# A change to a kernel

A Trainium2 kernel in raw Bass. Each change is traced through the code before it is run; then its result is given, and at the end why.

## The inputs

From the reference program:

~~~python
kernel_name = 'mk_gnn_ffn_d1_gnn_r16_3cc95a'
~~~

The reference program's inputs, by name, type and shape:

~~~text
x: float32 [625, 768]
src: int32 [10000]
dst: int32 [10000]
L0_gnn_W1: float32 [768, 768]
L0_gnn_b1: float32 [768]
L0_gnn_W2: float32 [768, 768]
L0_gnn_b2: float32 [768]
L0_ffn_ln1_g: float32 [768]
L0_ffn_ln1_b: float32 [768]
L0_ffn_ln2_g: float32 [768]
L0_ffn_ln2_b: float32 [768]
L0_ffn_Wq: float32 [12, 768, 64]
L0_ffn_Wk: float32 [12, 768, 64]
L0_ffn_Wv: float32 [12, 768, 64]
L0_ffn_Wp: float32 [768, 768]
L0_ffn_bp: float32 [768]
L0_ffn_Wg: float32 [768, 8]
L0_ffn_W1: float32 [8, 768, 3072]
L0_ffn_b1: float32 [8, 3072]
L0_ffn_W2: float32 [8, 3072, 768]
L0_ffn_b2: float32 [8, 768]
~~~

## The kernel

This version passes the check below. Parts that the changes do not touch are left out, as marked.

~~~python
from contextlib import ExitStack
import concourse.bass as bass
from concourse import mybir
F32 = mybir.dt.float32
F32R = mybir.dt.float32r
BF16 = mybir.dt.bfloat16
F16 = mybir.dt.float16
I32 = mybir.dt.int32
U32 = mybir.dt.uint32
ALU = mybir.AluOpType
ACT = mybir.ActivationFunctionType
AX = mybir.AxisListType.X
N, D = 625, 768
NE = 10000
H, HS = 12, 64
E, DF = 8, 3072
EPS = 1e-5
P = 125
C = N // P
HALF = 314
NP = 2 * HALF
DC = D // 128
HB = D // 2
PAIRS = H // 2
# ... lines 25 to 30 left out
CAP = 128
K_OVER = N // CAP
TILES = E + K_OVER
CH = 3 * D
FCH = DF // (CH // DC)
FW = CH // DC
JW = FW // 128
SCH = 2 * FCH
AHEAD = 3
# ... lines 40 to 45 stand in the diff
GNN1, GNN2, WV, WQ, WK, WP = range(6)
FRONT = 12
PAIR_FRONT = {(0, 1): 8, (0, 3): 9, (1, 1): 10}
F_SLOTS, F_RAWS = 3, 2
F_SLOT = (0, 1, 2, 0, 1, 2, 0, 3, 1, 2, 0, 1)
E_SLOT = 2
# ... lines 52 to 56 left out
P1_BANK = (6, 0, 2, 6, 0)
FILL_BUSY = 8
STEPS = PAIRS * C
# ... lines 60 to 67 stand in the diff
def build(nc, x, src, dst, gW1, gb1, gW2, gb2, ln1_g, ln1_b, ln2_g, ln2_b,
          Wq, Wk, Wv, Wp, bp, Wg, W1, b1, W2, b2, out):
    ctx = ExitStack()
    with ctx:
        def sb(name, shape, dt, stack=ctx):
            return stack.enter_context(nc.sbuf_tensor(name, shape, dt))
        def sem(name):
            return ctx.enter_context(nc.semaphore(name))
# ... lines 76 to 87 left out
        ident = sb("ident", [128, 128], F32)
        cmask = sb("cmask", [P, (C - 1) * P + 126], F32)
        before = sb("before", [P, P], BF16)
        onesb = sb("onesb", [P, P], BF16)
        tri8 = sb("tri8", [P, E, E], F32)
        shift8 = sb("shift8", [P, E], F32)
        iota8 = sb("iota8", [P, E], F32)
        capk = sb("capk", [P, K_OVER], F32)
        lnT = sb("lnT", [128, 4 * DC], F32)
# ... lines 97 to 99 left out
        bc = [sb(f"bc{i}", [128, D], F32) for i in range(2)]
# ... lines 101 to 119 left out
        wtok = sb("wtok", [P, C], F32)
        eidx = sb("eidx", [P, C], I32)
# ... lines 122 to 125 left out
        raw = [sb(f"raw{i}", [128, CH], F32) for i in range(F_RAWS)]
        whi = [sb(f"whi{i}", [128, CH], F32R) for i in range(F_SLOTS - 1)]
        wlo = [sb(f"wlo{i}", [128, CH], F32R) for i in range(F_SLOTS - 1)]
# ... lines 129 to 135 left out
        RB = 7680
# ... lines 137 to 154 left out
        R2 = region("r2", RB,
# ... lines 156 to 160 left out
                    [("x2", [P, C, D], F32), ("base", [P, C, D], F32)])
        R3 = region("r3", RB,
                    [("xs", [P, C, D], F32), ("tmp", [P, 2, D], F32),
# ... lines 164 to 171 stand in the diff
        whi += [R0["whi3"]]
        wlo += [R0["wlo3"]]
        whi, wlo = ([t[(n + E_SLOT) % SLOTS] for n in range(SLOTS)] for t in (whi, wlo))
        S, ohs, ohd = R0["S"], R0["ohs"], R0["ohd"]
# ... lines 176 to 184 left out
        hs, hgf, hg = R0["hs"], R0["hgf"], (R0["hgh"], R0["hgl"])
# ... lines 186 to 190 left out
        x2, base = R2["x2"], R2["base"]
        xs, tmp, b1r = R3["xs"], R3["tmp"], R3["b1r"]
        aff = (R1["aff0"], R2["aff1"])
# ... lines 194 to 203 stand in the diff
        def wide(b, rows_):
            return ps[0:rows_, b:b + 2, 0:HB]
        def halves(t):
            return t.rearrange("p (a b) -> p a b", a=2)
# ... lines 208 to 213 stand in the diff
        def pT_part(t, u):
            return t[:, u // 2 % 2, 0:min(u // 2 % C + 1, 4), P * (u % 2):P * (u % 2 + 1)]
        def last_turned():
# ... lines 217 to 247 left out
        s_iota, s_const, s_pool = sem("columns_numbered"), sem("consts_made"), sem("pool_steps")
        s_raw = [sem(f"raw_in{i}") for i in range(RAWS)]
        s_fhi, s_flo = sem("front_hi"), sem("front_lo")
        s_var, s_root = sem("variances_made"), sem("roots_made")
        s_vec, s_act = sem("vector_steps"), sem("scalar_steps")
        s_oh, s_ohused = sem("onehots_made"), sem("onehots_used")
        s_cint = sem("counts_read")
        s_ones, s_big, s_bigs, s_bigi = (sem(n) for n in ("ones_made", "big_marked", "big_summed", "big_known"))
        s_S, s_deg, s_dinv, s_Shi, s_Slo = (sem(n) for n in ("adj_made", "deg_done", "dinv_made", "adj_hi", "adj_lo"))
        s_lsum, s_nmean, s_lsq = sem("rows_summed"), sem("means_made"), sem("squares_summed")
        s_xc, s_xtr, s_xTh, s_xTl, s_xb = sem("x_centred"), sem("x_turned"), sem("xT_hi"), sem("xT_lo"), sem("x_plus_b2")
        s_p1, s_hev, s_h0h, s_h0l = sem("x_transformed"), sem("h0_read"), sem("h0_hi"), sem("h0_lo")
        s_ag0 = sem("first_aggregated")
        s_misc, s_miscev = sem("vectors_turned"), sem("vectors_read")
        s_agg, s_aggh, s_aggl = sem("aggregated"), sem("agg_hi", ), sem("agg_lo")
        s_tb, s_xw, s_t, s_hh, s_hl = sem("hidden_biased"), sem("transformed"), sem("hidden_scaled"), sem("hidden_hi"), sem("hidden_lo")
        s_x1, s_xf, s_n1, s_xfb = sem("x1_made"), sem("xf_made"), sem("n1_made"), sem("xf_plus_bp")
        s_n1T, s_aff, s_hTh, s_hTl, s_pad = (sem(n) for n in ("n1_turned", "h_scaled", "hT_hi", "hT_lo", "hT_padded"))
        s_pj, s_pjh, s_pjl = sem("projected"), sem("projected_hi"), sem("projected_lo")
        s_sc, s_mx, s_ex, s_rs = (sem(n) for n in ("scores_done", "max_made", "exp_made", "sum_inverted"))
        s_nm = [sem(n) for n in ("long_rows_normed", "short_rows_normed")]
        s_tr5, s_trh5, s_trl5 = sem("last_keys_turned"), sem("last_keys_hi"), sem("last_keys_lo")
        s_tr, s_trh, s_trl, s_pv, s_pvh, s_pvl = (sem(n) for n in (
            "probs_turned", "probs_hi", "probs_lo", "heads_done", "heads_hi", "heads_lo"))
        s_wp, s_x2, s_base, s_n2, s_n2T, s_h2T, s_gate = (sem(n) for n in (
# ... lines 273 to 279 stand in the diff
        s_hidev, s_hidT, s_bia, s_hTh2, s_hTl2 = (sem(n) for n in (
            "hid_read", "hid_turned", "hid_biased", "hidT_hi", "hidT_lo"))
        s_yg = [sem(f"y_back{c}") for c in range(C)]
        s_ohe, s_ohT, s_ohl, s_yhalf, s_yh, s_yl, s_sel, s_yin = (sem(n) for n in (
            "last_expert_marked", "marks_turned", "marks_ready", "last_y_half", "last_y_hi", "last_y_lo", "last_y_spread",
            "other_y_added"))
        s_yev, s_yst, s_zt, s_fin, s_out = (sem(n) for n in ("y_read", "y_stored", "zeros_made", "out_made", "out_stored"))
        s_fin2, s_out2 = sem("overflow_out_made"), sem("overflow_out_stored")
# ... lines 288 to 329 left out
        def _(sp):
# ... lines 331 to 336 left out
            for n in range(FRONT):
                m, half = divmod(n, 2)
# ... lines 339 to 384 left out
        def _(g):
            step = Count(g, s_pool)
            gp = nc.gpsimd
# ... lines 388 to 390 left out
            gp.affine_select(out=ident[:, :], in_=ident[:, :], compare_op=ALU.not_equal, fill=1.0,
                             base=0, pattern=[[-1, 128]], channel_multiplier=1).then_inc(s_const, 1)
            gp.memset(onesb[:, :], 1.0).then_inc(s_const, 1)
            step(gp.memset(cmask[:, :], 0.0))
            gp.affine_select(out=cmask[:, (C - 1) * P:], in_=cmask[:, (C - 1) * P:], compare_op=ALU.is_ge, fill=-1e30,
                             base=0, pattern=[[-1, 126]], channel_multiplier=1).then_inc(s_const, 1)
            step(gp.memset(before[:, :], 1.0))
            gp.affine_select(out=before[:, :], in_=before[:, :], compare_op=ALU.is_gt, fill=0.0,
                             base=0, pattern=[[1, P]], channel_multiplier=-1).then_inc(s_const, 1)
# ... lines 400 to 402 left out
            gp.affine_select(out=tri8[:, :, :], in_=tri8[:, :, :], compare_op=ALU.is_gt, fill=0.0,
                             base=0, pattern=[[1, E], [-1, E]], channel_multiplier=0).then_inc(s_const, 1)
# ... lines 405 to 409 left out
            for i, a in enumerate((gb1, gb2)):
                g.dma_start(bc[i][:, :], row(a).broadcast_to((128, D))).then_inc(s_bc, 16)
            g.wait_ge(s_bc, 32)
            g.wait_ge(s_hl, C)
            for c in range(C):
                gp.tensor_tensor(xs[:, c, :], xs[:, c, :], bc[1][0:P, :], ALU.add).then_inc(s_xb, 1)
            g.wait_ge(s_xb, C)
            g.dma_start(bc[1][:, :], row(bp).broadcast_to((128, D))).then_inc(s_bp, 16)
            g.wait_ge(s_bp, 16)
            for c in range(C):
                g.wait_ge(s_n1, c + 1)
                gp.tensor_tensor(xf[:, c, :], xf[:, c, :], bc[1][0:P, :], ALU.add).then_inc(s_xfb, 1)
# ... lines 422 to 428 stand in the diff
                g.dma_start(xfb[r0:r1, :, :], tok(xf_d)[r0:r1, :, :]).then_inc(s_xfld, 16)
            g.wait_ge(s_xfld, 32)
            gp.memset(bc[0][:, :], 0.0).then_inc(s_zt, 1)
            g.wait_ge(s_zt, 1)
            for t in range(TILES + 1):
                g.dma_start(hs_d[t * CAP:(t + 1) * CAP, :], bc[0][0:CAP, :]).then_inc(s_zero, 16)
            for t in range(E, TILES + 1):
                g.dma_start(ys_d[t * CAP:(t + 1) * CAP, :], bc[0][0:CAP, :]).then_inc(s_zero, 16)
            g.dma_start(ys_d[0:CAP, :], bc[0][0:CAP, :]).then_inc(s_yst, 16)
            g.wait_ge(s_sc, 2 * STEPS)
            for c in range(C):
                g.wait_ge(s_x1st[c], 32)
# ... lines 441 to 458 stand in the diff
            def y_out(t):
                g.wait_ge(s_yev, 2 * t)
                g.dma_start(ys_d[bass.ds(t * CAP, CAP), :], ysb[0:CAP, :]).then_inc(s_yst, 16)
            def y_back(c, at):
                g.indirect_dma_start(out=x2[:, c, :], out_offset=None, in_=ys_d[:, :],
                                     in_offset=bass.IndirectOffsetOnAxis(ap=at[:, c:c + 1], axis=0)
                                     ).then_inc(s_yg[c], 16)
            g.wait_ge(s_scat, 16 * C)
            next_in(0)
# ... lines 468 to 474 stand in the diff
            for c in range(C):
                y_back(c, slot1)
            for c in range(C):
                g.wait_ge(s_yg[c], 16)
            n_over = g.value_load(over[0:1, 0:1], min_val=0, max_val=K_OVER)
            with g.If(n_over > 0):
# ... lines 481 to 485 left out
                g.wait_ge(s_yin, C)
# ... lines 487 to 491 left out
        def _(a):
            act = nc.scalar
            def hi(out_, in_, s, func=ACT.Copy):
                act.activation(out_, in_, func).then_inc(s, 1)
            roots = [0]
            def root_of(n=1):
                roots[0] += 1
                a.wait_ge(s_var, roots[0])
                act.activation(root[:, 0:n], var[:, 0:n], ACT.Sqrt).then_inc(s_root, 1)
# ... lines 501 to 572 left out
            def h_turned(c):
# ... lines 574 to 576 left out
                for m in range(DC):
                    act.activation(aff[c % 2][:, m, :], blocks(2 * (c % 2), 128, DC, P)[:, m, :], ACT.Identity,
                                   scale=lnT[:, m:m + 1], bias=lnT[:, DC + m:DC + m + 1]).then_inc(s_aff, 1)
# ... lines 580 to 614 left out
            def split_hi(n, t):
                if isinstance(t, int) and n < SLOTS:
                    a.wait_ge(*USED[WK if n == 0 else WP])
                else:
                    a.wait_ge(s_used, SCH * t + n + 1 - SLOTS)
                a.wait_ge(s_raw[n % RAWS], (SCH // RAWS * 16) * t + FULL[n % RAWS] + 16 * (n // RAWS + 1))
                hi(whi[n % SLOTS][:, :], raw[n % RAWS][:, :], s_mhi)
            def exponent(u):
                n = score_cols(u)
                a.wait_ge(s_mx, u + 1)
                act.activation(pr[:, u % PRS, 0:n], pr[:, u % PRS, 0:n], ACT.Exp, bias=negmax[:, u % 4, :],
                               scale=-1.0, accum_out=ssum[:, u // 2 % 2, u % 2:u % 2 + 1]).then_inc(s_ex, 1)
            def normed(u):
                n = (u // 2 % C + 1) * P
                a.wait_ge(s_rs, u // 2 + 1)
                act.activation(pr[:, u % PRS, 0:n], pr[:, u % PRS, 0:n], ACT.Copy,
                               scale=rsum[:, u // 2 % 2, u % 2:u % 2 + 1]).then_inc(s_nm[1], 1)
# ... lines 632 to 655 left out
            def h2_turned(c):
                a.wait_ge(s_n2T, c + 1)
                for m in range(DC):
                    act.activation(h2T[:, m, c * P:(c + 1) * P], blocks(0, 128, DC, P)[:, m, :], ACT.Identity,
# ... lines 660 to 673 stand in the diff
                a.wait_ge(s_hgT, n_in)
                for m in part:
                    act.activation(hgf[:, m, :], blocks(6, 128, DC, CAP)[:, m, :], ACT.Identity,
                                   scale=lnT[:, 2 * DC + m:2 * DC + m + 1],
                                   bias=lnT[:, 3 * DC + m:3 * DC + m + 1]).then_inc(s_hga, 1)
# ... lines 679 to 687 stand in the diff
                act.activation(ysb[0:CAP, 0:HB], ps[0:CAP, 4, 0:HB], ACT.Copy).then_inc(s_yev, 1)
            def tile(t, first=False):
                for k in range(SCH):
                    if k == 0 and not first:
# ... lines 692 to 698 stand in the diff
                        if k >= 3:
                            a.wait_ge(s_hidT, FCH * t + k - 2)
                        act.activation(hid[0:CAP, (k - 1) % 2, :], ps[0:CAP, (k - 1) % 2, 0:FW], ACT.Copy
                                       ).then_inc(s_hidev, 1)
                    if 2 <= k <= FCH + 1:
                        a.wait_ge(s_bia, FCH * t + k - 1)
# ... lines 705 to 724 stand in the diff
            a.wait_ge(s_route, 1)
            n_over = a.value_load(over[0:1, 0:1], min_val=0, max_val=K_OVER)
            with a.If(n_over > 0):
# ... lines 728 to 732 left out
        def _(d):
            dve = nc.vector
            step = Count(d, s_vec)
            def lo(out_, in_, hi_, s, relu=False):
                if relu:
                    dve.scalar_tensor_tensor(out_, in_, 0.0, hi_, ALU.max, ALU.subtract).then_inc(s, 1)
                else:
                    dve.tensor_tensor(out_, in_, hi_, ALU.subtract).then_inc(s, 1)
# ... lines 741 to 790 left out
            for i in range(EC):
# ... lines 792 to 800 left out
                if i == FIRST_COUNTS_AT:
# ... lines 802 to 804 left out
                    for c in range(C):
                        last = dve.tensor_tensor(S[:, c, c * P:(c + 1) * P], S[:, c, c * P:(c + 1) * P],
# ... lines 807 to 932 left out
            for i in range(STEPS + 3):
# ... lines 934 to 938 left out
                if i < STEPS:
                    d.wait_ge(s_ex, 2 * i + 2)
                    dve.reciprocal(rsum[:, i % 2, :], ssum[:, i % 2, :]).then_inc(s_rs, 1)
# ... lines 942 to 950 left out
                if 2 <= i < STEPS + 2:
                    heads_out(i - 2)
            d.wait_ge(s_pv, STEPS)
            def split_lo(n, t):
# ... lines 955 to 1019 stand in the diff
            step(dve.scalar_tensor_tensor(ovend, ovb, 1.0 / CAP, nov, ALU.mult, ALU.add))
            step(dve.tensor_tensor(prod, ohe, tp[:, 0:1, :].broadcast_to((P, C, E)), ALU.mult))
            step(dve.reduce_sum(kk, prod, AX))
            step(dve.tensor_tensor(kk, kk, far, ALU.mult))
# ... lines 1024 to 1032 left out
            step(dve.reduce_sum(rt[0:1, 6, 32:32 + K_OVER], ok, AX))
            step(dve.tensor_scalar(rt[0:1, 6, 32:32 + K_OVER], rt[0:1, 6, 32:32 + K_OVER], float(E - 1), None, ALU.min))
            dve.tensor_copy(over[0:1, 1:1 + K_OVER], rt[0:1, 6, 32:32 + K_OVER]).then_inc(s_route, 1)
# ... lines 1036 to 1048 stand in the diff
                dve.tensor_copy(ysb[0:CAP, HB:D], ps[0:CAP, 5, 0:HB]).then_inc(s_yev, 1)
            def tile(e, t, first=False):
                for k in range(SCH):
                    if k == 0 and not first:
# ... lines 1053 to 1055 left out
                    if 2 <= k <= FCH + 1:
                        d.wait_ge(s_hidT, FCH * t + k - 1)
                        bcol = b1T[:, bass.ds(e * (DF // 128) + JW * (k - 2), JW)]
# ... lines 1059 to 1089 stand in the diff
                                         ALU.mult, ALU.add).then_inc(s_fin, 1)
            n_over = d.value_load(over[0:1, 0:1], min_val=0, max_val=K_OVER)
            with d.If(n_over > 0):
# ... lines 1093 to 1098 left out
                for c in range(C):
                    d.wait_ge(s_yg[c], 32)
                    dve.scalar_tensor_tensor(base[:, c, :], x2[:, c, :], wtok[:, c:c + 1], base[:, c, :],
                                             ALU.mult, ALU.add).then_inc(s_fin2, 1)
        @block.tensor
        def _(pe):
# ... lines 1105 to 1112 stand in the diff
                        lp = [t[:, m, c * P:(c + 1) * P] for t in lhs]
                        wp = [t[:, half * HB:(half + 1) * HB] for t in wpart(n, m)]
                        for i, (l, rr) in enumerate(pairs(lp, wp)):
                            ins = mm(ps[0:P, bank + half, 0:HB], l, rr,
                                     start=m == 0 and i == 0, stop=m == DC - 1 and i == 2)
                return ins
            def keep_busy(n, left, right, bank=7):
                for _ in range(n):
                    mm(ps[0:left.shape[-1], bank, 0:right.shape[-1]], left, right, start=True, stop=True)
            def turn_x(i):
                c, hf = divmod(i, 2)
                pe.wait_ge(s_xc, c + 1)
                if i >= 3:
                    pe.wait_ge(s_xTl, i - 2)
                for b in range(3):
# ... lines 1128 to 1130 left out
            def transform(c):
                rows_product(xT, 2 * GNN1, c, P1_BANK[c]).then_inc(s_p1, 1)
# ... lines 1133 to 1340 left out
            pe.wait_ge(s_pvl, 2 * (STEPS - C))
            pe.wait_ge(s_trl, 2 * STEPS)
            pe.wait_ge(*split(FRONT))
            def turn_n2(c):
                pe.wait_ge(s_n2, c + 1)
                if c:
                    pe.wait_ge(s_h2T, DC * c)
                for m in range(DC):
                    ins = nc.tensor.transpose(blocks(0, 128, DC, P)[:, m, :], n2[:, c, m * 128:(m + 1) * 128],
                                              ident[0:P, 0:P])
# ... lines 1351 to 1383 stand in the diff
                    pe.wait_ge(s_hgl, n_read)
                for m in range(DC):
# ... lines 1386 to 1410 stand in the diff
                        ins = nc.tensor.transpose(blocks(2 + k % 2, 128, JW, CAP)[:, j, :],
                                                  hid[0:CAP, k % 2, j * 128:(j + 1) * 128], ident[0:CAP, 0:CAP])
                    ins.then_inc(s_hidT, 1)
                for k in range(FCH):
                    pe.wait_ge(s_mlo, SCH * t + k + 1)
                    if not first or k >= 2:
# ... lines 1417 to 1422 stand in the diff
                            ins = mm(ps[0:CAP, k % 2, 0:FW], l, rr, start=m == 0 and j == 0, stop=m == DC - 1 and j == 2)
# ... lines 1424 to 1434 stand in the diff
                    pe.wait_ge(s_hTl2, FCH * t + k + 1)
                    i = (FCH + k) % SLOTS
                    for half in range(2):
                        for j in range(JW):
                            wp = [w_[:, j, half * HB:(half + 1) * HB] for w_ in (wview(whi[i]), wview(wlo[i]))]
                            lp = [hTT_part(i2, k)[:, j, :] for i2 in range(2)]
                            for jj, (l, rr) in enumerate(pairs(lp, wp)):
                                ins = mm(ps[0:CAP, 4 + half, 0:HB], l, rr, start=k == 0 and j == 0 and jj == 0,
                                         stop=k == FCH - 1 and j == JW - 1 and jj == 2)
                        if k == FCH - 1 and half == 0:
                            ins.then_inc(s_yhalf, 1)
                    ins.then_inc(s_used, 1)
# ... lines 1447 to 1470 stand in the diff
            pe.wait_ge(s_yl, 2)
            for c in range(3):
                spread_y(c, 1).then_inc(s_sel, 1)
            for c in range(3, C):
# ... lines 1475 to 1481 stand in the diff
            n_over = pe.value_load(over[0:1, 0:1], min_val=0, max_val=K_OVER)
            with pe.If(n_over > 0):
                pe.wait_ge(s_fin, C)
                with pe.Fori(0, K_OVER) as s:
# ... lines 1486 to 1504 left out
~~~

## The check

Each version is built for the chip and then run in the instruction-level simulator with its race detector on. The run must end, and the outputs must be finite and agree with the reference within bounds. A version can fail by a data race, a semaphore race, a deadlock, NaN or inf, wrong values, a read of memory that it has not written, or a refusal by the build. The simulator fills memory that was never written with NaN and refuses most reads of bytes that still belong to an earlier tile.

## Change 1, to the kernel above

~~~diff
--- before.py
+++ after.py
@@ -40,6 +40,9 @@
 LAST_BANK = (0, 2, 6, 4, 0)
 Y_BACK_AT = 10
 OVER_N2 = 5
+POOL_LOW = 2
+HALF_IN = DC // 2
+CHOICE_BANK = (6, 7, 4, 5, 0, 1)
 TILE_STEPS = {FCH + 2: (0, 1), FCH + 3: (2, 3), FCH + 4: (4, 5)}
 SLOTS = 4
 RAWS = 4
@@ -60,8 +63,9 @@
 PRS = 5
 SHORT = 2
 DRAIN_BUSY = 3
-TURN_BUSY = 24
-CHOICE_BUSY = 50
+NORM_BUSY = 40
+GATE_BUSY = 8
+SPLIT_BUSY = 30
 def pairs(hi_lo_a, hi_lo_b):
     (ah, al), (bh, bl) = hi_lo_a, hi_lo_b
     return ((ah, bh), (ah, bl), (al, bh))
@@ -164,8 +168,8 @@
                      ("b1r", [96, 2, 128], F32)],
                     [("vh", [P, C, D], F32R), ("vl", [P, C, D], F32R)],
                     [("n2", [P, C, D], F32), ("h2T", [128, DC, NP], F32)],
-                    [("oh7T", [128, C, P], F32R), ("oh8T", [128, C, P], F32R),
-                     ("r3pad", [128, RB - 2 * C * P - 2 * DF // 128 * CAP], F32),
+                    [("oh7T", [128, C, P], F32R),
+                     ("r3pad", [128, RB - C * P - 2 * DF // 128 * CAP], F32),
                      ("hTT", [128, FCH, 2, JW, CAP], F32R)])
         raw += [R1["raw2"], R1["raw3"]]
         front_w = [(whi[i], wlo[i]) for i in range(F_SLOTS)] + [(R2["whif"], R2["wlof"])]
@@ -194,10 +198,9 @@
         v = (R3["vh"], R3["vl"])
         n2, h2T = R3["n2"], R3["h2T"]
         rt, tp, iotac, oh0 = R1["rt"], R1["tp"], R1["iotac"], R1["oh0"]
-        oh7T, oh8T, hTT = R3["oh7T"], R3["oh8T"], R3["hTT"]
+        oh7T, hTT = R3["oh7T"], R3["hTT"]
         def hTT_part(i, n):
             return hTT[:, FCH - 1 - n, i, :, :]
-        b2h, b2l = whi[1][0:E, 0:D], wlo[1][0:E, 0:D]
         ps = ctx.enter_context(nc.psum_tensor("ps", [128, 8, 512], F32))
         def two(b, rows_=128):
             return ps[0:rows_, b:b + 2, 0:HALF]
@@ -208,6 +211,8 @@
         def blocks(b, rows_, n, width=128):
             flat = ps[0:rows_, b:b + 2, :].rearrange("p a b -> p (a b)")
             return flat[:, 0:n * 128].rearrange("p (n w) -> p n w", w=128)[:, :, 0:width]
+        def first_in(m):
+            return ps[0:128, CHOICE_BANK[m], 0:CAP]
         def turned_part(u):
             nb = min(u // 2 % C + 1, 4)
             return ps[0:P, 4 + u % 2, 0:512].rearrange("p (n w) -> p n w", w=128)[:, 0:nb, 0:P]
@@ -273,7 +278,9 @@
             "attn_projected", "x2_made", "base_made", "n2_made", "n2_turned", "h2T_made", "gates_done"))
         s_slot, s_oh8, s_rank, s_route = sem("rows_chosen"), sem("choice_made"), sem("ranks_done"), sem("routed")
         s_scat = sem("tokens_sent")
-        s_b2in, s_b2h, s_b2l = sem("b2_in"), sem("b2_hi"), sem("b2_lo")
+        s_b2g, s_base2 = [sem(f"b2_in{c}") for c in range(C)], sem("base_with_b2")
+        s_hgb, s_lg, s_rkread, s_cntread = (sem(n) for n in (
+            "tile_scaled_by_vector", "gates_read", "ranks_read", "totals_read"))
         s_iotac, s_oh0, s_hs, s_hgT, s_hga, s_hgh, s_hgl = (sem(n) for n in (
             "slots_numbered", "first_tile_chosen", "tile_in", "tile_turned", "tile_scaled", "tile_hi", "tile_lo"))
         s_used, s_mhi, s_mlo = (sem(n) for n in ("chunks_used", "expert_hi", "expert_lo"))
@@ -422,7 +429,6 @@
             g.wait_ge(s_xfb, C)
             for r0, r1 in PARTS:
                 g.dma_start(tok(xf_d)[r0:r1, :, :], xf[r0:r1, :, :]).then_inc(s_xfst, 16)
-            g.dma_start(bc[1][0:E, :], b2[:, :]).then_inc(s_b2in, 16)
             g.wait_ge(s_xfst, 32)
             g.wait_ge(s_pj, C + 2 * PAIRS)
             for r0, r1 in PARTS:
@@ -441,18 +447,32 @@
             for r0, r1 in PARTS:
                 g.dma_start(base[r0:r1, :, :], tok(x1_d)[r0:r1, :, :]).then_inc(s_x1ld, 16)
             g.wait_ge(s_x1ld, 32)
-            for c in range(C):
-                g.wait_ge(s_x2, c + 1)
-                gp.tensor_tensor(base[:, c, :], base[:, c, :], x2[:, c, :], ALU.add).then_inc(s_base, 1)
             g.wait_ge(s_pv, STEPS)
             gp.iota(iotac[:, :], pattern=[[1, CAP]], base=0, channel_multiplier=0,
                     allow_small_or_imprecise_dtypes=True).then_inc(s_iotac, 1)
+            def bias_rows(c):
+                g.wait_ge(s_oh8, 2 * c + 1)
+                g.wait_ge(s_n2, c + 1)
+                g.wait_ge(s_base, c + 1)
+                g.indirect_dma_start(out=x2[:, c, :], out_offset=None, in_=b2[:, :],
+                                     in_offset=bass.IndirectOffsetOnAxis(ap=eidx[:, c:c + 1], axis=0)
+                                     ).then_inc(s_b2g[c], 16)
+            for c in range(C):
+                g.wait_ge(s_x2, c + 1)
+                gp.tensor_tensor(base[:, c, :], base[:, c, :], x2[:, c, :], ALU.add).then_inc(s_base, 1)
+                if c >= 2:
+                    bias_rows(c - 2)
+            for n in range(POOL_LOW):
+                g.wait_ge(s_mhi, n + 1)
+                gp.tensor_tensor(wlo[n][:, :], raw[n][:, :], whi[n][:, :], ALU.subtract).then_inc(s_mlo, 1)
             g.wait_ge(s_zero, 16 * (TILES + 2 + K_OVER))
             g.wait_ge(s_slot, 1)
             g.wait_ge(s_n2, C)
             for c in range(C):
                 g.indirect_dma_start(out=hs_d[:, :], out_offset=bass.IndirectOffsetOnAxis(ap=slot[:, c:c + 1], axis=0),
                                      in_=n2[:, c, :], in_offset=None).then_inc(s_scat, 16)
+            for c in range(C - 2, C):
+                bias_rows(c)
             def next_in(t):
                 g.wait_ge(s_hgT, t + 1)
                 g.dma_start(hs[0:CAP, :], hs_d[bass.ds((t + 1) * CAP, CAP), :]).then_inc(s_hs, 16)
@@ -468,7 +488,7 @@
             with g.Fori(1, E) as t:
                 next_in(t)
                 y_out(t)
-            g.wait_ge(s_base, C)
+            g.wait_ge(s_base2, C)
             g.wait_ge(s_route, 1)
             g.wait_ge(s_yst, 16 * E)
             g.wait_ge(s_used, SCH * (E - 1) + Y_BACK_AT)
@@ -660,14 +680,12 @@
                                    scale=lnT[:, 2 * DC + m:2 * DC + m + 1],
                                    bias=lnT[:, 3 * DC + m:3 * DC + m + 1]).then_inc(s_h2T, 1)
             for c in range(C):
-                root_of()
                 if c >= 1:
                     h2_turned(c - 1)
-            h2_turned(C - 1)
+                root_of()
             a.wait_ge(s_x2, C)
             split_hi(0, 0)
-            a.wait_ge(s_oh8, 1)
-            act.activation(rt[:, 7, 0:C], rt[:, 6, 0:C], ACT.Exp).then_inc(s_act, 1)
+            h2_turned(C - 1)
             split_hi(1, 0)
             split_hi(2, 0)
             def tile_part(n_in, part):
@@ -679,9 +697,14 @@
             def tile_hi(n_a):
                 a.wait_ge(s_hga, n_a)
                 hi(hg[0][:, :, :], hgf[:, :, :], s_hgh)
-            tile_part(1, range(DC))
-            tile_hi(DC)
-            split_hi(3, 0)
+            a.wait_ge(s_hgT, 1)
+            for m in range(HALF_IN):
+                act.activation(hgf[:, m, :], first_in(m), ACT.Identity, scale=lnT[:, 2 * DC + m:2 * DC + m + 1],
+                               bias=lnT[:, 3 * DC + m:3 * DC + m + 1]).then_inc(s_hga, 1)
+            a.wait_ge(s_hga, HALF_IN)
+            hi(hg[0][:, 0:HALF_IN, :], hgf[:, 0:HALF_IN, :], s_hgh)
+            a.wait_ge(s_hgb, DC - HALF_IN)
+            hi(hg[0][:, HALF_IN:, :], hgf[:, HALF_IN:, :], s_hgh)
             def y_read(t):
                 a.wait_ge(s_used, SCH * t)
                 a.wait_ge(s_yst, 16 * t)
@@ -692,7 +715,7 @@
                         for n in range(AHEAD):
                             split_hi(n, t)
                         y_read(t)
-                    if k + AHEAD < SCH and not (first and k == 0):
+                    if k + AHEAD < SCH:
                         split_hi(k + AHEAD, t)
                     if 1 <= k <= FCH:
                         a.wait_ge(s_used, SCH * t + k)
@@ -705,20 +728,19 @@
                         if first and k - 2 == OVER_N2:
                             a.wait_ge(s_scat, 16 * C)
                         hi(hTT_part(0, k - 2), bia[:, k % 2, :, :], s_hTh2, ACT.Relu)
-                    if first and k - 2 == OVER_N2:
+                    if first and k == FCH:
+                        a.wait_ge(s_oh8, 2 * C)
+                        act.activation(rt[:, 7, 0:C], rt[:, 6, 0:C], ACT.Exp).then_inc(s_act, 1)
+                    if first and k == FCH + 6:
                         a.wait_ge(s_ohT, 1)
-                        hi(oh8T[0:E, :, :], blocks(4, E, C, P), s_ohl)
-                        hi(oh7T[:, :, :], blocks(6, 128, C, P), s_ohl)
+                        hi(oh7T[:, :, :], blocks(0, 128, C, P), s_ohl)
                     if k in TILE_STEPS:
                         tile_part(t + 2, TILE_STEPS[k])
                     if k == max(TILE_STEPS):
-                        tile_hi(DC * t + 2 * DC)
+                        tile_hi(DC * t + DC + HALF_IN)
             tile(0, first=True)
             with a.Fori(1, E) as t:
                 tile(t)
-            a.wait_ge(s_b2in, 16)
-            a.wait_ge(s_used, SCH * (E - 1) + FCH + 6)
-            hi(b2h, bc[1][0:E, :], s_b2h)
             for half in range(2):
                 a.wait_ge(*((s_used, SCH * E) if half else (s_yhalf, E)))
                 hi(whi[0][0:CAP, half * HB:(half + 1) * HB], ps[0:CAP, 4 + half, 0:HB], s_yh)
@@ -955,65 +977,83 @@
                 d.wait_ge(s_mhi, SCH * t + n + 1)
                 lo(wlo[n % SLOTS][:, :], raw[n % RAWS][:, :], whi[n % SLOTS][:, :], s_mlo)
             d.wait_ge(s_xfld, 32)
-            for c in range(C):
+            lg = rt[:, 0, 0:C * E].rearrange("p (c e) -> p c e", e=E)
+            mx8 = rt[:, 1, 0:C * E].rearrange("p (c e) -> p c e", e=E)
+            ix8 = rt[:, 2, 0:C * E].rearrange("p (c e) -> p c e", e=E).bitcast(U32)
+            ohe = rt[:, 3, 0:C * E].rearrange("p (c e) -> p c e", e=E)
+            ef5 = rt[:, 6, 8:8 + C]
+            ohb = rt[:, 4, 0:C * E // 2].bitcast(BF16).rearrange("p (c e) -> p c e", e=E)
+            rank8 = ps[0:P, 3, 0:C * E].rearrange("p (c e) -> p c e", e=E)
+            rank = rt[:, 5, 24:24 + C]
+            own = rt[:, 5, 32:32 + C]
+            prod = rt[:, 0, 0:C * E].rearrange("p (c e) -> p c e", e=E)
+            def normed_rows(c):
                 d.wait_ge(s_wp, c + 1)
                 dve.tensor_tensor(x2[:, c, :].rearrange("p (a b) -> p a b", a=2), wide(4 + 2 * (c % 2), P),
                                   xfb[:, c, :].rearrange("p (a b) -> p a b", a=2), ALU.add).then_inc(s_x2, 1)
                 d.wait_ge(s_x2, c + 1)
                 norm(n2[:, c, :], x2[:, c, :]).then_inc(s_n2, 1)
-            d.wait_ge(s_gate, 1)
-            lg = rt[:, 0, 0:C * E].rearrange("p (c e) -> p c e", e=E)
-            mx8 = rt[:, 1, 0:C * E].rearrange("p (c e) -> p c e", e=E)
-            ix8 = rt[:, 2, 0:C * E].rearrange("p (c e) -> p c e", e=E).bitcast(U32)
-            ohe = rt[:, 3, 0:C * E].rearrange("p (c e) -> p c e", e=E)
-            ef5 = rt[:, 6, 8:8 + C]
-            step(dve.tensor_copy(lg, ps[0:P, 2, 0:C * E].rearrange("p (c e) -> p c e", e=E)))
-            for c in range(C):
-                last = dve.max(mx8[:, c, :], lg[:, c, :])
-            step(last)
-            for c in range(C):
-                last = dve.max_index(ix8[:, c, :], mx8[:, c, :], lg[:, c, :])
-            step(last)
-            dve.tensor_tensor(rt[:, 6, 0:C], mx8[:, :, 0], mx8[:, :, 0], ALU.subtract)
-            dve.tensor_copy(eidx[:, :], ix8[:, :, 0])
-            step(dve.tensor_copy(ef5, ix8[:, :, 0]))
-            ohb = rt[:, 4, 0:C * E // 2].bitcast(BF16).rearrange("p (c e) -> p c e", e=E)
-            for to in (ohb, ohe):
-                last = dve.tensor_tensor(to, iota8[:, :].rearrange("p (o e) -> p o e", o=1).broadcast_to((P, C, E)),
-                                         ef5.rearrange("p (c o) -> p c o", o=1).broadcast_to((P, C, E)), ALU.is_equal)
-                last.then_inc(s_oh8, 1)
-            d.wait_ge(s_oh8, 2)
-            d.wait_ge(s_act, 1)
-            step(dve.reciprocal(rt[:, 7, 8:8 + C], rt[:, 7, 0:C]))
-            dve.tensor_tensor(wtok[:, :], rt[:, 7, 0:C], rt[:, 7, 8:8 + C], ALU.mult)
-            split_lo(0, 0)
-            d.wait_ge(s_rank, 1)
-            rank8 = ps[0:P, 3, 0:C * E].rearrange("p (c e) -> p c e", e=E)
-            cnt = ps[0:P, 3, C * E:C * E + E]
+            def chosen(c):
+                d.wait_ge(s_gate, c + 1)
+                dve.tensor_copy(lg[:, c, :], ps[0:P, 2, c * E:(c + 1) * E]).then_inc(s_lg, 1)
+                d.wait_ge(s_lg, c + 1)
+                step(dve.max(mx8[:, c, :], lg[:, c, :]))
+                step(dve.max_index(ix8[:, c, :], mx8[:, c, :], lg[:, c, :]))
+                step(dve.tensor_copy(ef5[:, c:c + 1], ix8[:, c, 0:1]))
+                dve.tensor_copy(eidx[:, c:c + 1], ix8[:, c, 0:1])
+                for to in (ohb, ohe):
+                    dve.tensor_scalar(to[:, c, :], iota8[:, :], ef5[:, c:c + 1], None, ALU.is_equal).then_inc(s_oh8, 1)
+            def placed(c0, c1):
+                d.wait_ge(s_rank, c1)
+                d.wait_ge(s_oh8, 2 * c1)
+                dve.tensor_tensor(prod[:, c0:c1, :], rank8[:, c0:c1, :], ohe[:, c0:c1, :], ALU.mult
+                                  ).then_inc(s_rkread, c1 - c0)
+                d.wait_ge(s_rkread, c1)
+                step(dve.reduce_sum(rank[:, c0:c1], prod[:, c0:c1, :], AX))
+                step(dve.scalar_tensor_tensor(own[:, c0:c1], ef5[:, c0:c1], float(CAP), rank[:, c0:c1],
+                                              ALU.mult, ALU.add))
+                for c in range(c0, c1):
+                    dve.tensor_scalar(oh0[:, c, :], iotac[:, :], own[:, c:c + 1], None, ALU.is_equal).then_inc(s_oh0, 1)
+            normed_rows(0)
+            normed_rows(1)
+            chosen(0)
+            normed_rows(2)
+            chosen(1)
+            normed_rows(3)
+            chosen(2)
+            normed_rows(4)
+            d.wait_ge(s_iotac, 1)
+            placed(0, 3)
+            chosen(3)
+            placed(3, 4)
+            chosen(4)
+            placed(4, 5)
+            d.wait_ge(s_hgT, 1)
+            for m in range(HALF_IN, DC):
+                dve.tensor_scalar(hgf[:, m, :], first_in(m), lnT[:, 2 * DC + m:2 * DC + m + 1],
+                                  lnT[:, 3 * DC + m:3 * DC + m + 1], ALU.mult, ALU.add).then_inc(s_hgb, 1)
+            for i, part in enumerate((slice(0, HALF_IN), slice(HALF_IN, DC))):
+                d.wait_ge(s_hgh, i + 1)
+                lo(hg[1][:, part, :], hgf[:, part, :], hg[0][:, part, :], s_hgl)
+            d.wait_ge(s_rank, C + 1)
+            cnt = ps[0:P, 2, C * E:C * E + E]
             nov = rt[:, 5, 0:E]
             ovend = rt[:, 5, 8:8 + E]
             ovb = rt[:, 5, 16:16 + E]
-            rank = rt[:, 5, 24:24 + C]
-            own = rt[:, 5, 32:32 + C]
             far = rt[:, 5, 40:40 + C]
             kk = rt[:, 6, 16:16 + C]
             away = rt[:, 6, 24:24 + C]
             home = rt[:, 9, 0:C]
             tk = rt[:, 8, 0:E * K_OVER].rearrange("p (e k) -> p e k", k=K_OVER)
             ok = rt[0:1, 4, 0:E * K_OVER].rearrange("p (s e) -> p s e", e=E)
-            prod = rt[:, 0, 0:C * E].rearrange("p (c e) -> p c e", e=E)
             dve.tensor_tensor(tk, cnt.rearrange("p (e o) -> p e o", o=1).broadcast_to((P, E, K_OVER)),
-                              capk[:, :].rearrange("p (o k) -> p o k", o=1).broadcast_to((P, E, K_OVER)), ALU.is_gt)
-            step(dve.tensor_tensor(prod, rank8, ohe, ALU.mult))
-            dve.reduce_sum(nov, tk, AX)
-            step(dve.reduce_sum(rank, prod, AX))
-            dve.tensor_tensor(tp[:, :, :], tri8[:, :, :],
-                              nov.rearrange("p (o e) -> p o e", o=1).broadcast_to((P, E, E)), ALU.mult)
-            step(dve.scalar_tensor_tensor(own, ef5, float(CAP), rank, ALU.mult, ALU.add))
-            d.wait_ge(s_iotac, 1)
-            for c in range(C):
-                dve.tensor_scalar(oh0[:, c, :], iotac[:, :], own[:, c:c + 1], None, ALU.is_equal).then_inc(s_oh0, 1)
-            d.wait_ge(s_oh0, C)
+                              capk[:, :].rearrange("p (o k) -> p o k", o=1).broadcast_to((P, E, K_OVER)), ALU.is_gt
+                              ).then_inc(s_cntread, 1)
+            d.wait_ge(s_cntread, 1)
+            step(dve.reduce_sum(nov, tk, AX))
+            dve.tensor_tensor(rt[:, 6, 0:C], mx8[:, :, 0], mx8[:, :, 0], ALU.subtract)
+            step(dve.tensor_tensor(tp[:, :, :], tri8[:, :, :],
+                                   nov.rearrange("p (o e) -> p o e", o=1).broadcast_to((P, E, E)), ALU.mult))
             dve.tensor_scalar(far, rank, float(CAP), None, ALU.is_ge)
             step(dve.reduce_sum(ovb, tp[:, :, :], AX))
             dve.tensor_tensor(tp[:, 0, :], ovb, shift8[:, :], ALU.add)
@@ -1036,13 +1076,7 @@
             def tile_in(n_h):
                 d.wait_ge(s_hgh, n_h)
                 lo(hg[1][:, :, :], hgf[:, :, :], hg[0][:, :, :], s_hgl)
-            split_lo(1, 0)
-            split_lo(2, 0)
-            tile_in(1)
-            for c in range(C):
-                dve.tensor_scalar(oh0[:, c, :], iotac[:, :], float(CAP * (E - 1)), own[:, c:c + 1],
-                                  ALU.add, ALU.is_equal).then_inc(s_ohe, 1)
-            split_lo(3, 0)
+            d.wait_ge(s_mlo, POOL_LOW)
             def y_read(t):
                 d.wait_ge(s_used, SCH * t)
                 d.wait_ge(s_yst, 16 * t)
@@ -1059,31 +1093,45 @@
                         dve.tensor_tensor(bia[:, k % 2, :, :], blocks(2 + k % 2, 128, JW, CAP),
                                           bcol.rearrange("p (j o) -> p j o", o=1).broadcast_to((128, JW, CAP)),
                                           ALU.add).then_inc(s_bia, 1)
-                    if k + 2 < SCH and not (first and k < 2):
+                    if k + 2 < SCH:
                         split_lo(k + 2, t)
                     if 2 <= k <= FCH + 1:
                         d.wait_ge(s_hTh2, FCH * t + k - 1)
                         if first and k - 2 == OVER_N2:
                             d.wait_ge(s_scat, 16 * C)
                         lo(hTT_part(1, k - 2), bia[:, k % 2, :, :], hTT_part(0, k - 2), s_hTl2, relu=True)
+                    if first and k == FCH + 2:
+                        for c in range(C):
+                            dve.tensor_scalar(oh0[:, c, :], iotac[:, :], float(CAP * (E - 1)), own[:, c:c + 1],
+                                              ALU.add, ALU.is_equal).then_inc(s_ohe, 1)
+                        d.wait_ge(s_act, 1)
+                        step(dve.reciprocal(rt[:, 7, 8:8 + C], rt[:, 7, 0:C]))
+                        step(dve.tensor_tensor(wtok[:, :], rt[:, 7, 0:C], rt[:, 7, 8:8 + C], ALU.mult))
+                    if first and FCH + 3 <= k < FCH + 3 + C:
+                        c = k - FCH - 3
+                        d.wait_ge(s_base, c + 1)
+                        d.wait_ge(s_b2g[c], 16)
+                        dve.scalar_tensor_tensor(base[:, c, :], x2[:, c, :], wtok[:, c:c + 1], base[:, c, :],
+                                                 ALU.mult, ALU.add).then_inc(s_base2, 1)
                     if k == max(TILE_STEPS) + 1:
-                        tile_in(t + 2)
+                        tile_in(t + 3)
             tile(0, 0, first=True)
             with d.Fori(1, E) as t:
                 tile(t, t)
-            d.wait_ge(s_b2h, 1)
-            lo(b2l, bc[1][0:E, :], b2h, s_b2l)
-            d.wait_ge(s_base, C)
-            for c in range(C):
+            def others_y(c):
+                d.wait_ge(s_base2, c + 1)
                 d.wait_ge(s_yg[c], 16)
                 dve.scalar_tensor_tensor(base[:, c, :], x2[:, c, :], wtok[:, c:c + 1], base[:, c, :],
                                          ALU.mult, ALU.add).then_inc(s_yin, 1)
+            for c in range(C - 1):
+                others_y(c)
             for half in range(2):
                 d.wait_ge(s_yh, half + 1)
                 part = slice(half * HB, (half + 1) * HB)
                 lo(wlo[0][0:CAP, part], ps[0:CAP, 4 + half, 0:HB], whi[0][0:CAP, part], s_yl)
-            d.wait_ge(s_yin, C)
-            for c in range(C):
+            others_y(C - 1)
+            for c in range(C):
+                d.wait_ge(s_yin, c + 1)
                 d.wait_ge(s_sel, c + 1)
                 bv = base[:, c, :].rearrange("p (a b) -> p a b", a=2)
                 dve.scalar_tensor_tensor(bv, wide(LAST_BANK[c], P), wtok[:, c:c + 1], bv,
@@ -1105,8 +1153,10 @@
             mm = nc.tensor.matmul
             def wpart(n, c):
                 return [wview(t)[:, c % 3, :] for t in front_w[F_SLOT[n + c // 3]]]
-            def rows_product(lhs, n, c, bank, ready=None):
+            def rows_product(lhs, n, c, bank, ready=None, between=None):
                 for m in range(DC):
+                    if between and m == DC // 2:
+                        between()
                     if ready and m in ready:
                         pe.wait_ge(*ready[m])
                     for half in range(2):
@@ -1351,33 +1401,60 @@
                 ins.then_inc(s_n2T, 1)
             def gate_products(c):
                 pe.wait_ge(s_h2T, DC * (c + 1))
+                if c:
+                    pe.wait_ge(s_lg, c)
                 for m in range(DC):
                     ins = mm(ps[0:P, 2, c * E:(c + 1) * E], h2T[:, m, c * P:(c + 1) * P], wg[:, m, :],
                              start=m == 0, stop=m == DC - 1)
+                ins.then_inc(s_gate, 1)
+            ohb = rt[:, 4, 0:C * E // 2].bitcast(BF16).rearrange("p (c e) -> p c e", e=E)
+            def ranks(c):
+                pe.wait_ge(s_oh8, 2 * c + 1)
+                if c >= 3:
+                    pe.wait_ge(s_rkread, c)
+                for b in range(c + 1):
+                    ins = mm(ps[0:P, 3, c * E:(c + 1) * E], before[:, :] if b == c else onesb[:, :], ohb[:, b, :],
+                             start=b == 0, stop=b == c)
+                ins.then_inc(s_rank, 1)
+            def choice(c, part):
+                pe.wait_ge(s_oh0, c + 1)
+                for m in part:
+                    ins = mm(first_in(m), n2[:, c, m * 128:(m + 1) * 128], oh0[:, c, :], start=c == 0, stop=c == C - 1)
                 return ins
+            def busy(n, bank):
+                keep_busy(n, onesb[:, :], onesb[:, :], bank)
             pe.wait_ge(s_wg, 16)
             for c in range(C):
                 if c >= 2:
                     pe.wait_ge(s_x2, c - 1)
-                rows_product(q, 2 * WP, c, 4 + 2 * (c % 2), None if c else {DC - 1: (s_pvl, 2 * STEPS)}).then_inc(s_wp, 1)
-                if c >= 2:
-                    gate_products(c - 2)
+                rows_product(q, 2 * WP, c, 4 + 2 * (c % 2), None if c else {DC - 1: (s_pvl, 2 * STEPS)},
+                             (lambda b=c - 2: gate_products(b)) if c >= 2 else None).then_inc(s_wp, 1)
                 if c >= 1:
                     turn_n2(c - 1)
-            keep_busy(TURN_BUSY, onesb[:, :], onesb[:, :], 3)
-            turn_n2(C - 1)
-            gate_products(C - 2)
-            gate_products(C - 1).then_inc(s_gate, 1)
-            keep_busy(TURN_BUSY, onesb[:, :], onesb[:, :], 3)
-            pe.wait_ge(s_oh8, 1)
-            ohb = rt[:, 4, 0:C * E // 2].bitcast(BF16).rearrange("p (c e) -> p c e", e=E)
-            for c in range(C):
-                for b in range(c + 1):
-                    mm(ps[0:P, 3, c * E:(c + 1) * E], before[:, :] if b == c else onesb[:, :], ohb[:, b, :],
-                       start=b == 0, stop=b == c)
+                if c >= 2:
+                    ranks(c - 2)
+            pe.wait_ge(s_x2, 4)
+            busy(NORM_BUSY, 7)
+            gate_products(3)
+            turn_n2(4)
+            busy(GATE_BUSY, 7)
+            pe.wait_ge(s_x2, C)
+            choice(0, range(4))
+            ranks(3)
+            choice(1, range(4))
+            gate_products(4)
+            choice(2, range(4))
+            for c in range(3):
+                choice(c, range(4, DC))
+            ranks(4)
+            pe.wait_ge(s_lg, C)
             for b in range(C):
-                ins = mm(ps[0:P, 3, C * E:(C + 1) * E], onesb[:, :], ohb[:, b, :], start=b == 0, stop=b == C - 1)
+                ins = mm(ps[0:P, 2, C * E:(C + 1) * E], onesb[:, :], ohb[:, b, :], start=b == 0, stop=b == C - 1)
             ins.then_inc(s_rank, 1)
+            choice(3, range(DC))
+            choice(4, range(DC)).then_inc(s_hgT, 1)
+            pe.wait_ge(s_rkread, C)
+            busy(SPLIT_BUSY, 3)
             def tile_in(came, n_in, n_read):
                 pe.wait_ge(came, n_in)
                 if n_read is not None:
@@ -1386,25 +1463,17 @@
                     ins = nc.tensor.transpose(blocks(6, 128, DC, CAP)[:, m, :], hs[0:CAP, m * 128:(m + 1) * 128],
                                               ident[0:CAP, 0:CAP])
                 ins.then_inc(s_hgT, 1)
-            keep_busy(CHOICE_BUSY, onesb[:, :], onesb[:, :], 4)
-            pe.wait_ge(s_oh0, C)
-            for m in range(DC):
-                for c in range(C):
-                    ins = mm(blocks(6, 128, DC, CAP)[:, m, :], n2[:, c, m * 128:(m + 1) * 128], oh0[:, c, :],
-                             start=c == 0, stop=c == C - 1)
-            ins.then_inc(s_hgT, 1)
-            keep_busy(TURN_BUSY, onesb[:, :], onesb[:, :], 3)
             def marks_turned():
                 pe.wait_ge(s_ohe, C)
                 for c in range(C):
-                    nc.tensor.transpose(blocks(6, 128, C, P)[:, c, :], oh0[:, c, :], ident[0:P, 0:P])
-                for c in range(C):
-                    ins = nc.tensor.transpose(blocks(4, E, C, P)[:, c, :], rt[:, 3, c * E:(c + 1) * E], ident[0:P, 0:P])
+                    ins = nc.tensor.transpose(blocks(0, 128, C, P)[:, c, :], oh0[:, c, :], ident[0:P, 0:P])
                 ins.then_inc(s_ohT, 1)
             def tile(t, first=False):
-                pe.wait_ge(s_hgl, t + 1)
+                pe.wait_ge(s_hgl, t + (1 if first else 2))
                 def turn_hid(k):
                     pe.wait_ge(s_hidev, FCH * t + k + 1)
+                    if first and k == 0:
+                        pe.wait_ge(s_cntread, 1)
                     if not first or k >= 2:
                         pe.wait_ge(s_bia, FCH * t + k - 1)
                     for j in range(JW):
@@ -1417,6 +1486,8 @@
                         pe.wait_ge(s_hidev, FCH * t + k - 1)
                     i = k % SLOTS
                     for m in range(DC):
+                        if first and k == 0 and m == HALF_IN:
+                            pe.wait_ge(s_hgl, 2)
                         wp = [w[i][:, m * FW:(m + 1) * FW] for w in (whi, wlo)]
                         lp = [g_[:, m, :] for g_ in hg]
                         for j, (l, rr) in enumerate(pairs(lp, wp)):
@@ -1424,11 +1495,7 @@
                     ins.then_inc(s_used, 1)
                     if k:
                         turn_hid(k - 1)
-                    if first and k == 1:
-                        marks_turned()
-                if first:
-                    pe.wait_ge(s_ohl, 2)
-                else:
+                if not first:
                     pe.wait_ge(s_yev, 2 * t)
                 for k in range(FCH):
                     pe.wait_ge(s_mlo, SCH * t + FCH + k + 1)
@@ -1447,24 +1514,19 @@
                     if k == 0:
                         turn_hid(FCH - 1)
                     if k == 1:
-                        tile_in(s_hs, 16 * t + 16, t + 1)
+                        tile_in(s_hs, 16 * t + 16, t + 2)
+                    if first and k == 4:
+                        marks_turned()
             tile(0, first=True)
             with pe.Fori(1, E) as t:
                 tile(t)
-            def bias_y(c, half):
-                for i, t in enumerate((b2h, b2l)):
-                    mm(ps[0:P, LAST_BANK[c] + half, 0:HB], oh8T[0:E, c, :], t[:, half * HB:(half + 1) * HB],
-                       start=i == 0, stop=False)
             def spread_y(c, half):
                 for i, t in enumerate((whi[0], wlo[0])):
                     ins = mm(ps[0:P, LAST_BANK[c] + half, 0:HB], oh7T[:, c, :], t[0:CAP, half * HB:(half + 1) * HB],
-                             start=False, stop=i == 1)
+                             start=i == 0, stop=i == 1)
                 return ins
-            pe.wait_ge(s_b2l, 1)
-            pe.wait_ge(s_hga, DC * (E + 1))
-            for c in range(3):
-                for half in range(2):
-                    bias_y(c, half)
+            pe.wait_ge(s_ohl, 1)
+            pe.wait_ge(s_hga, DC * E + HALF_IN)
             pe.wait_ge(s_yl, 1)
             for c in range(3):
                 spread_y(c, 0)
@@ -1475,7 +1537,6 @@
                 if c == C - 1:
                     pe.wait_ge(s_fin, 1)
                 for half in range(2):
-                    bias_y(c, half)
                     ins = spread_y(c, half)
                 ins.then_inc(s_sel, 1)
             pe.wait_ge(s_route, 1)
~~~

### Trace

1. Hunks, in order.
- Constants: `POOL_LOW = 2`, `HALF_IN = 3`, `CHOICE_BANK = (6, 7, 4, 5, 0, 1)`, new busy counts.
- R3: `oh8T` dropped, pad grown by `C * P`; `b2h`, `b2l` dropped.
- `first_in(m)`: one PSUM bank per m.
- New semaphores `s_b2g[c]`, `s_base2`, `s_hgb`, `s_lg`, `s_rkread`, `s_cntread`.
- GpSimd: b2 load removed; `bias_rows` gathers b2 into `x2`; two low splits move here; final wait on `s_base2`.
- ScalarE: reordered tail; first tile read from `first_in`; Exp and `oh7T` move later.
- VectorE: routing per chunk (`chosen`, `placed`); `cnt` to bank 2; `wtok`, `s_ohe`, `s_base2` inside tile 0.
- TensorE: gates, ranks and choices interleaved; marks to banks 0 and 1; `bias_y` removed.

2. Sizes: C = 5, DC = 6, FW = 384, FCH = 8, SCH = 16, JW = 3, K_OVER = 4. The pad keeps `hTT` near offset 7680 − 6144 = 1536 words, as before.

3. Is `eidx` complete when the gather reads it? In `chosen(c)` the order on VectorE is `step(tensor_copy(ef5...))`, then `dve.tensor_copy(eidx[:, c:c + 1], ix8[:, c, 0:1])` with no increment, then two `tensor_scalar` that increment `s_oh8`. `bias_rows(c)` waits `s_oh8 >= 2c + 1`, the increment of the next VectorE instruction. The Trainium skill, "PSUM — Partial Sum Buffer", states that the VectorE queue is strict FIFO and that an engine-attached increment fires on completion. So the increment follows the copy. This is the thinnest edge seen so far.

4. `x2` overwritten by the gather: readers are the norm (`s_n2 >= c + 1`) and the GpSimd add (`s_base >= c + 1`); both are waited. The VectorE reader waits `s_b2g[c] >= 16`. `y_back` overwrites `x2` after `s_base2 >= C`. Each buffer has its own DMA semaphore. Closed.

5. Does GpSimd deadlock? `bias_rows(0)` runs at c = 2, after `s_x2 >= 3`, and needs `s_oh8 >= 1`. VectorE gives `chosen(0)` before `normed_rows(2)`; `gate_products(0)` sits inside `rows_product` c = 2 and needs `s_h2T >= 6`. ScalarE order is root 0, `h2_turned(0)`, root 1; `turn_n2(0)` follows product c = 1, needing only root 0. `bias_rows(2)` at c = 4 needs `chosen(2)`, which precedes `normed_rows(4)`. No cycle.

6. Middle of the chain: PE c = 3 holds gate(1), needing `h2_turned(1)` and `s_lg >= 1`; `h2_turned(1)` needs `turn_n2(1)` from c = 2 and follows root 1. `ranks(0)` at c = 2 needs `chosen(0)`, which follows `normed_rows(1)`. At c = 4: gate(2), `turn_n2(3)` needs `s_n2 >= 4`; VectorE reaches `normed_rows(3)` after `chosen(1)`. All satisfiable. Tail: gate(3), `turn_n2(4)`, then `choice(0)` needs `placed(0, 3)`, which needs `s_rank >= 3`, already issued. `ranks(3)` needs `chosen(3)` and `s_rkread >= 3`; gate(4) needs `s_lg >= 4`. `ranks(4)` needs `s_rkread >= 4`. Every wait is met by earlier work.

7. Bank 2. Gate(c) writes after `s_lg >= c`; the count matmuls after `s_lg >= 5`; `turn_hid(0)` after `s_cntread`. Bank 3: `ranks(0..2)` write before `placed(0, 3)` reads at `s_rank >= 3`; later writes wait `s_rkread`; `busy(SPLIT_BUSY, 3)` waits `s_rkread >= 5`. Finished groups keep their data when a later `start` clears bits.

8. Choice banks. Products use banks 4/5 for c = 0, 2, 4 and 6/7 for c = 1, 3. `busy(NORM_BUSY, 7)` waits `s_x2 >= 4`, the read of c = 3. Choices in 6, 7, 4, 5 wait `s_x2 >= 5`. `busy(GATE_BUSY, 7)` precedes `choice(0)`, whose start overwrites. Banks 0/1 (m = 4, 5) come after gate(4), which waited `s_h2T >= 30`. Each open group owns its bank, and no other matmul lands in it between c = 0 and c = 4. Sound.

9. Readers of `first_in`: ScalarE banks 6, 7, 4; VectorE banks 5, 0, 1, so no shared bank. PE tile 0, k = 0 writes bank 0 after `s_hgl >= 1`; that `lo` follows the VectorE reads in FIFO order. Bank 1 follows `s_hgl >= 2`. Banks 4 to 7 are rewritten later still.

10. Counts. `s_hgh` and `s_hgl` reach 2 after the first load, so the load in tile t gives t + 3 on `s_hgh`; `tile_in(t + 3)` matches. PE tile t ≥ 1 waits t + 2: tile 1 waits 3. `n_read = t + 2` is the current load's count. `s_hga`: 3, plus 6 per tile; `tile_hi(6t + 9)` gives 9 at t = 0; the end is 3 + 48 = 51 = `DC * E + HALF_IN`. Consistent. The overflow loops call these functions in lines left out.

11. Can `s_mlo` be met by the wrong increment? GpSimd makes increments 1 and 2; VectorE runs `d.wait_ge(s_mlo, POOL_LOW)` before `split_lo(2, 0)` at k = 0. Values stay ordered. GpSimd reaches its splits before the `s_slot` wait, needing only `s_mhi >= 2`; `split_hi(1, 0)` follows `h2_turned(4)`. `raw[n]`, `whi[n]` match `n % 4`. The refill of `raw` is in lines left out. `split_hi(3, 0)` now runs at k = 0 with the same waits.

12. `rt` aliases. `prod` and `lg` share row 0: `placed(0, 3)` writes chunks 0 to 2 after their `max_index` steps; `chosen(3)` writes chunk 3 only. `rt[:, 6, 0:C]` is written without an increment, followed by `step` on the `tp` product. The Exp at k = 8 waits `s_oh8 >= 10`, which does not cover that write, but at k = 2 ScalarE waited `s_bia >= 1`, incremented later in the VectorE stream. Ordered through `s_bia`.

13. `oh0` rewrite at k = 10 of tile 0: PE's choices ended at `s_hgT >= 1`, which VectorE waited. `wtok` waits `s_act >= 1` and is stepped before k = 11 to 15 (c = 0 to 4, all below SCH). Earlier uses of `wtok` would lie in lines left out.

14. `marks_turned` writes banks 0/1 at second-phase k = 4. The last ScalarE reads of those banks are `s_hidev` 7 and 8, waited by `turn_hid(6)` and `turn_hid(7)`. ScalarE reads them at k = 14; PE tile 1 writes bank 0 after `s_hgl >= 3`, which follows `tile_hi` at k = 12, not k = 14. But it also waits `s_mlo >= 17`, which needs `split_hi(0, 1)`, issued after k = 14 on ScalarE. Closed by that chain. `oh7T` lies over `n2`, free since `s_scat >= 80` at k = 7. `marks_turned` needs `s_ohe` from VectorE k = 10, which needs only PE work up to `turn_hid(7)`; `s_hTl2` counts are complete by k = 9.

15. Ending. `spread_y` now opens its own group. Bank 4 (c = 3) follows `s_yl >= 2`; bank 0 for c = 4 follows `s_fin >= 1`; banks 6/7 follow `s_hga >= 51`. VectorE reads banks 4/5 after `s_yh`. `others_y(4)` precedes the final loop, and each c waits `s_yin`. The bias term is `wtok * b2[eidx]` in both versions, added once per token.

16. Weighing. No certain fault appears. Possible ones, in order: a race on `eidx` or on `raw` if the unseen refill counted on VectorE; then a builder limit from ten more semaphores, whose total cannot be formed. The riskiest new access is the gather's read of `eidx`, closed by `g.wait_ge(s_oh8, 2 * c + 1)`. The forecast is a pass.

Verdict before the run: it passes the check (chance of passing: 66 in 100).

### Result

The version passed the check. It also gave the right result on a Trainium2 chip.

## Why change 1 passed

A near version failed with a data race:

~~~text
PsumBankConflict: PSUM bank conflict (core 0): DVE READ(ps) and the earlier PE WRITE(ps) both use PSUM bank 3, partitions 0-31, and nothing orders them: the earlier instruction is PE instruction #2662 and engine DVE is only synchronized with PE instructions through #2622.
Prior Instruction I-7325 :  PE Matmult out=[dt.float32@ps_set+1792:[[4096, 125], [1, 125]]] in=[dt.bfloat16@onesb_set:[[125, 125], [1, 125]], dt.bfloat16@onesb_set:[[125, 125], [1, 125]]] start_tensor_calc=True stop_tensor_calc=True tile_size=(128, 128) tile_position=(0, 0) 
[cut]
~~~

From that version to this one (the hunks that bear on the fault; 10 others are left out):

~~~diff
--- before.py
+++ after.py
@@ -999,5 +1007,7 @@
                 d.wait_ge(s_rank, c1)
                 d.wait_ge(s_oh8, 2 * c1)
-                step(dve.tensor_tensor(prod[:, c0:c1, :], rank8[:, c0:c1, :], ohe[:, c0:c1, :], ALU.mult))
+                dve.tensor_tensor(prod[:, c0:c1, :], rank8[:, c0:c1, :], ohe[:, c0:c1, :], ALU.mult
+                                  ).then_inc(s_rkread, c1 - c0)
+                d.wait_ge(s_rkread, c1)
                 step(dve.reduce_sum(rank[:, c0:c1], prod[:, c0:c1, :], AX))
                 step(dve.scalar_tensor_tensor(own[:, c0:c1], ef5[:, c0:c1], float(CAP), rank[:, c0:c1],
@@ -1155,7 +1167,7 @@
                                      start=m == 0 and i == 0, stop=m == DC - 1 and i == 2)
                 return ins
-            def keep_busy(n, left, right, bank=7, at=0):
+            def keep_busy(n, left, right, bank=7):
                 for _ in range(n):
-                    mm(ps[0:left.shape[-1], bank, at:at + right.shape[-1]], left, right, start=True, stop=True)
+                    mm(ps[0:left.shape[-1], bank, 0:right.shape[-1]], left, right, start=True, stop=True)
             def turn_x(i):
                 c, hf = divmod(i, 2)
@@ -1397,16 +1411,17 @@
             def ranks(c):
                 pe.wait_ge(s_oh8, 2 * c + 1)
+                if c >= 3:
+                    pe.wait_ge(s_rkread, c)
                 for b in range(c + 1):
                     ins = mm(ps[0:P, 3, c * E:(c + 1) * E], before[:, :] if b == c else onesb[:, :], ohb[:, b, :],
                              start=b == 0, stop=b == c)
                 ins.then_inc(s_rank, 1)
-            def choice(c):
+            def choice(c, part):
                 pe.wait_ge(s_oh0, c + 1)
-                for m in range(DC):
-                    ins = mm(blocks(6, 128, DC, CAP)[:, m, :], n2[:, c, m * 128:(m + 1) * 128], oh0[:, c, :],
-                             start=c == 0 and m % 4 == 0, stop=c == C - 1)
+                for m in part:
+                    ins = mm(first_in(m), n2[:, c, m * 128:(m + 1) * 128], oh0[:, c, :], start=c == 0, stop=c == C - 1)
                 return ins
-            def busy(n):
-                keep_busy(n, onesb[:, :], onesb[:, :], 3, 256)
+            def busy(n, bank):
+                keep_busy(n, onesb[:, :], onesb[:, :], bank)
             pe.wait_ge(s_wg, 16)
             for c in range(C):
@@ -1419,21 +1434,26 @@
                 if c >= 2:
                     ranks(c - 2)
-            busy(NORM_BUSY)
+            pe.wait_ge(s_x2, 4)
+            busy(NORM_BUSY, 7)
             gate_products(3)
             turn_n2(4)
-            busy(GATE_BUSY)
-            pe.wait_ge(s_x2, 4)
-            choice(0)
+            busy(GATE_BUSY, 7)
+            pe.wait_ge(s_x2, C)
+            choice(0, range(4))
             ranks(3)
-            choice(1)
+            choice(1, range(4))
             gate_products(4)
-            choice(2)
+            choice(2, range(4))
+            for c in range(3):
+                choice(c, range(4, DC))
             ranks(4)
+            pe.wait_ge(s_lg, C)
             for b in range(C):
-                ins = mm(ps[0:P, 3, C * E:(C + 1) * E], onesb[:, :], ohb[:, b, :], start=b == 0, stop=b == C - 1)
+                ins = mm(ps[0:P, 2, C * E:(C + 1) * E], onesb[:, :], ohb[:, b, :], start=b == 0, stop=b == C - 1)
             ins.then_inc(s_rank, 1)
-            choice(3)
-            choice(4).then_inc(s_hgT, 1)
-            busy(SPLIT_BUSY)
+            choice(3, range(DC))
+            choice(4, range(DC)).then_inc(s_hgT, 1)
+            pe.wait_ge(s_rkread, C)
+            busy(SPLIT_BUSY, 3)
             def tile_in(came, n_in, n_read):
                 pe.wait_ge(came, n_in)
~~~

The most fragile place is PSUM bank 3, which TensorE fills with ranks while VectorE reads `rank8` in `placed`. The deciding rule is in the Trainium skill, "PSUM — Partial Sum Buffer": two engines collide on the same bank and quadrant even at disjoint columns. The message applies that rule.

The near version had `keep_busy(n, onesb[:, :], onesb[:, :], 3, 256)`. The blamed write is `ps_set+1792`, which is 3 × 512 + 256, with `onesb` as both operands. The message does not show the reader; it is likely the `rank8` product in `placed(0, 3)`. Its only wait on TensorE is `s_rank >= 3`, the end of `ranks(2)`. The matmuls of `busy(NORM_BUSY)`, 40 of them by the passing version's constant, came straight after, and #2662 − #2622 = 40.

The passing version runs `busy(NORM_BUSY, 7)` behind `pe.wait_ge(s_x2, 4)`, and `busy(GATE_BUSY, 7)` likewise in bank 7. Later bank 3 writes wait for the reads: `pe.wait_ge(s_rkread, c)` in `ranks` for c ≥ 3, and `pe.wait_ge(s_rkread, C)` before `busy(SPLIT_BUSY, 3)`. `s_rkread` reaches 3, 4 and 5 at the three `placed` calls. The counts moved to bank 2, behind `s_lg`. Dropping any one of these waits alone is not run.

The trace in hindsight. Steps 7 and 8 decided it. Step 5, "needing only root 0": `turn_n2(0)` waits `s_n2 >= 1`, which also needs `s_wp >= 1`; no cycle results. Step 16, "ten more semaphores": the diff adds 5 + 1 + 4 = 10 and removes `s_b2in`, `s_b2h`, `s_b2l`, so seven more. Steps 10, 11 and 13 rested on left-out lines: the overflow loops, the `raw` refill and earlier uses of `wtok`. The pass settles these for the check's inputs, along with the semaphore limit. Step 3's `eidx` order raised no report. Step 16 ranked `eidx` riskiest, while the near run failed at bank 3.

To carry over. When filler matmuls or interleaved groups move next to VectorE or ScalarE reads of PSUM, list each bank's readers and find the semaphore that orders every TensorE write against them; a column offset inside the same bank does not separate the two.
